# A change to a kernel

A Trainium2 kernel in raw Bass. Each change is traced through the code before it is run; then its result is given, and at the end why.

## The inputs

The reference program's inputs, by name, type and shape:

~~~text
x: float32 [2, 1024, 256]
ctx_768: float32 [2, 154, 192]
L0_attn_Wq: float32 [256, 256]
L0_attn_bq: float32 [256]
L0_attn_Wk: float32 [256, 256]
L0_attn_bk: float32 [256]
L0_attn_Wv: float32 [256, 256]
L0_attn_bv: float32 [256]
L0_attn_Wf: float32 [256, 256]
L0_attn_bf: float32 [256]
L0_xattn_Wq: float32 [256, 256]
L0_xattn_bq: float32 [256]
L0_xattn_Wk: float32 [192, 256]
L0_xattn_bk: float32 [256]
L0_xattn_Wv: float32 [192, 256]
L0_xattn_bv: float32 [256]
L0_xattn_Wo: float32 [256, 256]
L0_xattn_bo: float32 [256]
L0_ffn_router_w: float32 [256, 8]
L0_ffn_w1: float32 [8, 256, 704]
L0_ffn_v1: float32 [8, 256, 704]
L0_ffn_w2: float32 [8, 704, 256]
L0_ffn_bias: float32 [256]
L1_attn_W_qkv: float32 [256, 768]
L1_attn_b_qkv: float32 [768]
L1_attn_W_out: float32 [256, 256]
L1_attn_b_out: float32 [256]
L1_xattn_wq: float32 [256, 256]
L1_xattn_bq: float32 [256]
L1_xattn_wk: float32 [192, 256]
L1_xattn_bk: float32 [256]
L1_xattn_wv: float32 [192, 256]
L1_xattn_bv: float32 [256]
L1_xattn_wo: float32 [256, 256]
L1_xattn_bo: float32 [256]
L1_ffn_g1: float32 [256]
L1_ffn_Wq: float32 [256, 256]
L1_ffn_Wdkv: float32 [256, 128]
L1_ffn_Wuk: float32 [128, 256]
L1_ffn_Wuv: float32 [128, 256]
L1_ffn_Wo: float32 [256, 256]
L1_ffn_g2: float32 [256]
L1_ffn_gate_w: float32 [256, 8]
L1_ffn_w1: float32 [8, 256, 512]
L1_ffn_w2: float32 [8, 512, 256]
~~~

## The kernel

This version passes the check below. Parts that the changes do not touch are left out, as marked.

~~~python
from contextlib import ExitStack
import numpy as np
import concourse.bass as bass
from concourse import mybir
F32 = mybir.dt.float32
BF16 = mybir.dt.bfloat16
I32 = mybir.dt.int32
U32 = mybir.dt.uint32
ACT = mybir.ActivationFunctionType
ALU = mybir.AluOpType
AX = mybir.AxisListType
ds = bass.ds
P = 128
NB, S, D = 2, 1024, 256
T = NB * S
NT = T // P
TPB = S // P
DC = D // P
H, HD = 16, 16
HG = 4
SC, CW = 154, 192
NX = 8
F0, F1 = 704, 512
NTILE = 2 * T // P + NX
NSLOT = NTILE * P
QSCALE = 1.0 / float(np.sqrt(HD))
NEG = -1e30
CLAMP = 10000.0
PART_Q = (0, 1, 2, 0, 1, 0)
PART_K = (0, 0, 0, 1, 1, 2)
STK = 16 * len(PART_Q)
FIRST_MAX = 2
NPLACE = 4
LAST_STAGE = 99
def wait(eng, sem, value, start=0):
    if isinstance(value, int) and value <= 0:
        return
    eng.wait_ge(sem, start + value)
def hold(eng, sem, value, marker):
    eng.wait_ge(sem, value)
    eng.sem_inc(marker, 1)
def attention_units(mode, keys):
    units = []
    for qb in range(TPB):
        if keys < S:
            units.append((qb, (0, 1, 2, 3), 0, keys))
            continue
        lo = qb * P if mode == "bwd" else 0
        hi = (qb + 1) * P if mode in ("fwd", "causal") else keys
        if hi - lo <= 512:
            units += [(qb, (0, 1), lo, hi - lo), (qb, (2, 3), lo, hi - lo)]
        else:
            units += [(qb, (h,), lo, hi - lo) for h in range(HG)]
    return units
def attention_steps(mode, keys):
    steps = []
    for qh in range(2):
        blocks = range(-(-keys // P))
        if mode == "bwd":
            blocks = [b for b in reversed(blocks) if b >= 4 * qh]
        elif mode in ("fwd", "causal"):
            blocks = [b for b in blocks if b < 4 * qh + 4]
        blocks = list(blocks)
        for kb in blocks:
            c0, c1, diag = 0, 512, None
            d = kb - 4 * qh
            if mode in ("fwd", "causal") and d >= 0:
                c0, diag = d * P, d * P
            if mode == "bwd" and d < 4:
                c1, diag = (d + 1) * P, d * P
            steps.append((qh, kb, min(kb * P, keys - P), c0, c1, diag, kb == blocks[0], kb == blocks[-1]))
    return steps
def block_events(n_steps, half_end, n_units, first, lag, before):
    events, given, copied = [], 0, None
    span = max(1, n_steps - 2 - first)
    def values(k):
        nonlocal copied
        old, k = k < lag, (before if k < lag else 0) + k - lag
        if k < 0:
            return
        events.append(("PV", k, old))
        if old and k == before - 1:
            events.append(("OC", 1, old))
            copied = (1, old)
        elif not old and k == half_end:
            events.append(("OC", 0, old))
            copied = (0, old)
    for k in range(n_steps):
        due = min(n_units, -(-n_units * max(0, k + 1 - first) // span))
        units = [("A", u) for u in range(given, due)]
        given = due
        early = (len(units) + 1) // 2
        if k == 0:
            values(k)
        events += [("ST", k, 0)] + units[0:1] + [("ST", k, 1)] + units[1:early]
        if n_units and k == n_steps - 2:
            events += [("MT",), ("MS",)]
        if k > 0:
            values(k)
        units = units[early:]
        events += [("ST", k, 2)] + units[0:1] + [("ST", k, 3), ("CL", k)]
        if copied is not None:
            events += [("OT",) + copied] + units[1:] + [("ON",) + copied]
            copied = None
        else:
            events += units[1:]
    assert given == n_units
    return events
class Attention:
    def __init__(self, name, modes, keys, alibi, clip, q_scr, k_scr, vx):
        self.name, self.modes, self.keys = name, modes, keys
        self.alibi, self.clip = alibi, clip
        self.q_scr, self.k_scr, self.vx = q_scr, k_scr, vx
        self.kblocks = (keys + P - 1) // P
        self.mrow = STK + (6 if alibi else 0)
        self.units = [attention_units(m, keys) for m in modes]
        self.steps = [attention_steps(m, keys) for m in modes]
        self.nu = [len(u) for u in self.units]
        self.ns = [len(s) for s in self.steps]
        self.n_prob = 4
        self.lag = 2
        self.events = []
        for slot in range(2):
            ends = {k: s[0] for k, s in enumerate(self.steps[slot]) if s[7] and k + 1 < self.ns[slot]}
            (half_end,) = ends
            first = FIRST_MAX if keys == S else 0
            self.events.append([block_events(self.ns[slot], half_end, n, first, self.lag, before)
                                for n, before in ((self.nu[1 - slot], self.ns[1 - slot]), (0, self.ns[1 - slot]),
                                                  (self.nu[1 - slot], 0))])
        self.last = [("PV", self.ns[1] - n, True) for n in range(self.lag, 0, -1)] + \
                    [("OC", 1, True), ("OT", 1, True), ("ON", 1, True)]
        self.loads = 9 + (2 if alibi else 0)
    def part(self, slot, k):
        return (k + (self.ns[0] if slot else 0)) % self.n_prob
    def unit(self, slot, i, k):
        return i * (self.nu[0] + self.nu[1]) + (self.nu[0] if slot else 0) + k
    def step(self, slot, i, k):
        return i * (self.ns[0] + self.ns[1]) + (self.ns[0] if slot else 0) + k
def build_decoder(nc, a, out):
    stack = ExitStack()
    with stack:
        words = 52900
        arena = stack.enter_context(nc.sbuf_tensor("arena", [P, words], F32))
        psum = stack.enter_context(nc.psum_tensor("psum", [P, 8 * 512], F32))
        bank = [psum[:, 512 * n:512 * n + 512] for n in range(8)]
        sems = {}
        def sem(name):
            if name not in sems:
                sems[name] = stack.enter_context(nc.semaphore(name))
            return sems[name]
        top = [0]
        def take(n):
            top[0] += n
            assert top[0] <= words, top[0]
            return arena[:, top[0] - n:top[0]]
        x_tok = take(NT * D).rearrange("p (t d) -> p t d", t=NT)
        ident = take(P)
        identb = take(P // 2).bitcast(BF16)
        mask_right = take(P // 2).bitcast(BF16)
        mask_left = take(P // 2).bitcast(BF16)
        lower = take(P // 2).bitcast(BF16)
        onesb = take(P // 2).bitcast(BF16)
        pick_max = take(P // 2).bitcast(BF16)
        minus_clamp = take(1)
        eps_col = take(1)
        halves = take(16)
        expert_rank = take(NT * NX).rearrange("p (t e) -> p t e", t=NT)
        slot_i = take(2 * NT).bitcast(I32).rearrange("p (k t) -> p k t", k=2)
        gate_w = take(2 * NT).rearrange("p (k t) -> p k t", k=2)
        tile_expert = take(NTILE).bitcast(I32)
        tile_no = take(NTILE)
        wslots = [take(2576) for _ in range(2)]
        tok_base = top[0]
        o_tok = take(NT * D)
        ats_base = top[0]
        ats = take(TPB * D).rearrange("p (t d) -> p t d", t=TPB)
        att = take(TPB * D).rearrange("p (t c q) -> p t c q", t=TPB, c=DC)
        w2_low = arena[:, tok_base:top[0]]
        r_tok = take(TPB * D).rearrange("p (t d) -> p t d", t=TPB)
        xts_flat = take(DC * S)
        xts = xts_flat.rearrange("p (c t) -> p c t", c=DC)
        xb_base = top[0]
        xb = take(2 * 512).rearrange("p (s t d) -> p s t d", s=2, t=2)
        exp_base = top[0] - TPB * D - DC * S - 2 * 512
        route_base = top[0]
        u_f = take(2 * 512).rearrange("p (s t) -> p s t", s=2)
        parts = take(2 * 768).bitcast(BF16).rearrange("p (s k t) -> p s k t", s=2, k=3)
        mv = take(TPB * 2 * 2).rearrange("p (n t k) -> p n t k", n=2, t=TPB)
        bst = take(TPB * 2 * 6).rearrange("p (n t k) -> p n t k", n=2, t=TPB)
        rstd = take(TPB * 2).rearrange("p (n t) -> p n t", n=2)
        ptmp = take(4)
        h_tok = ats
        lat = att.rearrange("p t c q -> p (t c q)")[:, 0:S]
        w2_high = take(2 * NX * D)
        att_base = top[0]
        stk = [[take(HG * S // 2).bitcast(BF16).rearrange("p (h t) -> p h t", h=HG) for _ in range(2)]
               for _ in range(2)]
        rest_base = top[0]
        prob = take(2 * HG * 512).rearrange("p (s h q) -> p s h q", s=2, h=HG)
        v_st = [take(TPB * HG * 32).rearrange("p (k h w) -> p k h w", k=TPB, h=HG) for _ in range(2)]
        stack_words = HG * S // 2
        floor_t = take(HG * 512).rearrange("p (h q) -> p h q", h=HG)
        clipped = take(2 * 512).rearrange("p (s q) -> p s q", s=2)
        o_sb = take(512)
        mstat = take(2 * 32).rearrange("p (s m) -> p s m", s=2)
        m_f = take(P)
        m_parts = take(3 * P // 2).bitcast(BF16).rearrange("p (k q) -> p k q", k=3)
        orec = take(16)
        v_base = top[0]
        v_tok = take(NT * D)
        q_all = [arena[:, at0:at0 + 4 * stack_words].bitcast(BF16).rearrange("p (i h t) -> p i h t", i=2 * NB, h=HG)
                 for at0 in (att_base, ats_base)]
        assert ats_base + 4 * stack_words <= top[0] and 4 * stack_words == 4 * TPB * D
        kx_words = 2 * NB * HG * SC // 2
        k_all = [v_tok[:, 1024 + n * kx_words:1024 + (n + 1) * kx_words].bitcast(BF16)
                 .rearrange("p (i h t) -> p i h t", i=2 * NB, h=HG) for n in range(2)]
        places = w2_high[:, 0:NPLACE * 768].bitcast(BF16).rearrange("p (s k t) -> p s k t", s=NPLACE, k=3)
        rest = arena[:, rest_base:rest_base + NPLACE * 512].rearrange("p (s t) -> p s t", s=NPLACE)
        zeros = ats.rearrange("p t d -> p (t d)")[:, 0:NSLOT // TPB * D // P]
        wu_all = arena[:, att_base:att_base + NX * DC * 2 * F0]
        assert att_base + NX * DC * 2 * F0 <= words
        gathered = arena[:, att_base:att_base + 2 * NT * D].rearrange("p (k t d) -> p k t d", k=2, t=NT)
        scr = {}
        def dram(name, shape, dt=F32):
            return nc.dram_tensor(name, shape, dt, kind="Internal").ap()
        q_scr = dram("q_parts", (2, 2, NB, 3 * 64, S), BF16)
        k_scr = dram("k_parts", (2, 2, NB, 3 * 64, S), BF16)
        kx_scr = [dram(f"kx_parts{n}", (2, 2, NB, 3 * 64, SC), BF16) for n in range(2)]
        vx_scr = [dram(f"vx{n}", (P, 4, 4, 64)) for n in range(2)]
        xs_scr = dram("slot_rows", (NSLOT, D))
        ys_scr = dram("slot_out", (NSLOT, D))
        stage_done = sem("stage_done")
        stages = []
        def weight_slot(n):
            w = wslots[n % 2]
            return w
        wdefs = []
        def weights(*items):
            w, at, views, loads = wslots[len(wdefs) % 2], 0, [], []
            for kind, src in items:
                if kind == "mat":
                    rows, cols = src.shape
                    c = (rows + P - 1) // P
                    v = w[:, at:at + c * cols].rearrange("p (c n) -> p c n", c=c)
                    at += c * cols
                    if rows % P:
                        for k in range(c):
                            n = min(P, rows - k * P)
                            loads.append((v[0:n, k, :], src[k * P:k * P + n, :]))
                    else:
                        loads.append((v, src.rearrange("(c p) n -> p c n", p=P)))
                elif kind == "row":
                    v = w[:, at:at + D]
                    at += D
                    loads.append((v, src.partition_broadcast(P)))
                else:
                    v = w[:, at:at + DC]
                    at += DC
                    loads.append((v, src.rearrange("(c p) -> p c", p=P)))
                views.append(v)
            assert at <= 2576, at
            wdefs.append(loads)
            return views
        def load_weights(sp, n):
            if n < len(wdefs):
                for dst, src in wdefs[n]:
                    sp.dma_start(dst, src, allow_slow_non_contiguous=True).then_inc(sem(f"weights{n}"), 16)
        def weights_ready(eng, n):
            eng.wait_ge(sem(f"weights{n}"), 16 * len(wdefs[n]))
        def setup_pool(pool):
            c0 = sem("const_base")
            nc.gpsimd.memset(ident, 0.0)
            nc.gpsimd.memset(lower, 1.0)
            nc.gpsimd.memset(onesb, 1.0)
            nc.gpsimd.memset(halves, -0.5)
# ... lines 276 to 299 left out
        def setup_sp(sp):
            load_weights(sp, 0)
        def load_inputs(sp):
            load_context_rows(sp)
            sp.dma_start(x_tok, a["x"].rearrange("b (t p) d -> p (b t) d", p=P)).then_inc(sem("x_loaded"), 16)
        def zero_slots(sp):
            sp.wait_ge(sem("const_base"), 1)
            rows = NSLOT // TPB
            for n in range(TPB):
                sp.dma_start(xs_scr[n * rows:(n + 1) * rows, :].rearrange("(p r) d -> p (r d)", p=P),
                             zeros).then_inc(sem("slots_zeroed"), 16)
        stages.append(("setup", {"pool": setup_pool, "sp": setup_sp}))
        def load_queries(sp, at, s, i):
            if not (isinstance(i, int) and i == 0):
                sp.wait_ge(sem(f"att_ld{s}"), 48 * i)
            row = 0
            for n in (3, 2, 1):
                sp.dma_start(q_all[s][row:row + 16 * n, ds(i, 1)].rearrange("p o h t -> p (o h) t"),
                             at.q_scr[s].rearrange("j b (k d h) t -> (j b) (k d) h t", k=3, h=HG)[ds(i, 1), 0:16 * n]
                             .rearrange("o d h t -> (o d) h t")).then_inc(sem(f"att_ld{s}"), 16)
                row += 16 * n
# ... lines 321 to 337 left out
        def load_ones(sp, at):
            for s in range(2):
                sp.dma_start(stk[s][1][at.mrow:at.mrow + 3, :, :], a["ones"][0:3, :, :]).then_inc(sem("att_ones"), 16)
        def load_first(sp, at):
            if at.keys < S:
                load_queries(sp, at, 0, 0)
            else:
                load_group(sp, at, 0, 0)
        def token_stage(name, wn, source, norm, rms, outs, w, x_out=True, rows_out=False, final=False,
                        extra_sp=None, extra_late=False, following=None):
            def t(n):
                return sem(f"tok_{n}")
# ... lines 350 to 374 left out
            def load_xt(sp, b):
                sp.dma_start(xts, a["xT"][:, b * S:(b + 1) * S].rearrange("(c p) t -> p c t", p=P))\
                    .then_inc(t("xt_in"), 16)
# ... lines 378 to 463 left out
            def gather_rows(pool, b, u):
                rows_in = sem(f"{name}_rows{u // 2}")
                if b and u % 2 == 0:
                    pool.wait_ge(rows_in, 64 * b)
                n = b * TPB + u
                for k in range(2):
                    nc.gpsimd.indirect_dma_start(
                        out=gathered[:, k, n, :], out_offset=None, in_=ys_scr,
                        in_offset=bass.IndirectOffsetOnAxis(ap=slot_i[:, k, n:n + 1].bitcast(U32), axis=0))\
                        .then_inc(rows_in, 16)
            def pool_third(pool, b, n):
                s = n % NPLACE
                pool.wait_ge(t("second"), b * nqk + n + 1)
                nc.gpsimd.tensor_tensor(places[:, s, 2, :], rest[:, s, :], places[:, s, 1, :],
                                        ALU.subtract).then_inc(t("third"), 1)
            def pool_norm(pool, b, p):
                if not norm:
                    return
                hold(pool, t("mv"), b * TPB + 2 * p + 2, t("held_pool"))
                nc.gpsimd.tensor_scalar(rstd[:, 0, 2 * p:2 * p + 2], mv[:, 0, 2 * p:2 * p + 2, 1], 1e-5, None,
                                        ALU.add).then_inc(t("pool_n"), 1)
                pool.wait_ge(t("pool_n"), b * 2 * n_pairs + 2 * p + 1)
                nc.gpsimd.tensor_tensor(rstd[:, 0, 2 * p:2 * p + 2], rstd[:, 0, 2 * p:2 * p + 2],
                                        halves[:, 0:2], ALU.pow).then_inc(t("pool_n"), 1)
# ... lines 488 to 502 left out
            def act_second(act, b, n):
                s = n % NPLACE
                act.wait_ge(t("rest_u"), b * nqk + n + 1)
                nc.scalar.activation(places[:, s, 1, :], rest[:, s, :], ACT.Copy).then_inc(t("second"), 1)
            def act_prog(act):
# ... lines 508 to 511 left out
                with act.Fori(0, NB) as b:
                    def stage_rows(p):
                        nc.scalar.activation(
                            ats[:, 2 * p:2 * p + 2, :].rearrange("p u (g w) -> p u g w", g=4),
                            o_tok.rearrange("p (g n) -> p g n", g=4)[:, :, ds(b * (TPB * 64) + p * 128, 128)]
                            .rearrange("p g (u w) -> p u g w", u=2), ACT.Copy).then_inc(t("ats"), 1)
# ... lines 518 to 540 left out
                    for half in range(2):
# ... lines 542 to 549 left out
                        for k, _ in half_work[half] if nw else ():
# ... lines 551 to 555 left out
                            elif k in qk_no:
# ... lines 557 to 562 left out
                                if kind == "qk" and o[2] is not None:
                                    nc.scalar.activation(places[:, s, 0, :], bank[6 + k % 2][:, :], ACT.Identity,
                                                         bias=o[2][:, f:f + 1]).then_inc(t("first"), 1)
                                else:
                                    nc.scalar.activation(places[:, s, 0, :], bank[6 + k % 2][:, :], ACT.Copy)\
                                        .then_inc(t("first"), 1)
                            if waiting is not None:
                                act_second(act, b, waiting)
# ... lines 571 to 578 left out
                    def tra(p):
                        for u in (2 * p, 2 * p + 1):
                            if u == 2 * p:
                                pe.wait_ge(t("ats"), b * n_pairs + p + 1)
                                pe.wait_ge(t("att"), 2 + b * n_pairs + p - 1)
                            for c in range(DC):
                                at = (u % 2) * D + c * P
                                last = nc.tensor.transpose(bank[p % 2][:, at:at + P], ats[:, u, c * P:c * P + P],
                                                           ident)
                        last.then_inc(t("tra_ps"), 1)
                    def prj(p):
                        pe.wait_ge(t("att"), 2 + b * n_pairs + p + 1)
                        pe.wait_ge(t("r"), 2 + b * n_pairs + p - 1)
                        for u in (2 * p, 2 * p + 1):
                            for c in range(DC):
                                last = nc.tensor.matmul(bank[2 + p % 2][:, (u % 2) * D:(u % 2) * D + D],
                                                        att[:, u, c, :], wo[:, c, :],
                                                        start=(c == 0), stop=(c == DC - 1))
                        last.then_inc(t("prj_ps"), 1)
# ... lines 598 to 699 left out
                    def moments(p, n, src, ready, value, done):
                        dve.wait_ge(ready, value)
                        for u in (2 * p, 2 * p + 1):
                            nc.vector.bn_stats(bst[:, n, u, :], src[:, u, :]).then_inc(t(f"st{n}"), 1)
                        for u in (2 * p, 2 * p + 1):
                            hold(dve, t(f"st{n}"), b * TPB + u + 1, t("held_dve"))
                            nc.vector.bn_aggr(mv[:, n, u, :], bst[:, n, u, :]).then_inc(t(done), 1)
                    def norm_rows(p):
                        if source == "comb":
                            dve.wait_ge(t("root"), b * n_pairs + p + 1)
                            nc.vector.reciprocal(rstd[:, 0, 2 * p:2 * p + 2], rstd[:, 0, 2 * p:2 * p + 2])\
                                .then_inc(t("inverse"), 1)
                            dve.wait_ge(t("inverse"), b * n_pairs + p + 1)
                        else:
                            dve.wait_ge(t("pool_n"), b * 2 * n_pairs + 2 * p + 2)
                        for u in (2 * p, 2 * p + 1):
                            nc.vector.tensor_scalar(r_tok[:, u, :], r_tok[:, u, :], mv[:, 0, u, 0:1],
                                                    rstd[:, 0, u:u + 1], ALU.subtract, ALU.mult)\
                                .then_inc(t("xs"), 1)
                    def rms_rows(p):
                        dve.wait_ge(t("pool_r"), b * 4 * n_pairs + 4 * p + 4)
                        if p == 0:
                            if source == "proj":
                                dve.wait_ge(t("tra_ps"), 1 + (b + 1) * n_pairs)
                        for u in (2 * p, 2 * p + 1):
                            nc.vector.scalar_tensor_tensor(out=h_tok[:, u, :], in0=r_tok[:, u, :],
                                                           scalar=rstd[:, 1, u:u + 1], in1=rms,
                                                           op0=ALU.mult, op1=ALU.mult).then_inc(t("h"), 1)
# ... lines 728 to 746 left out
            def dve_unit(dve, b, k, kind, o, f, half):
# ... lines 748 to 753 left out
                if kind in ("qk", "klat"):
                    n = qk_no[k]
                    s = n % NPLACE
                    dve.wait_ge(t("work_ps"), 1 + b * nw + k + 1)
                    dve.wait_ge(t("first"), b * nqk + n + 1)
                    dve.wait_ge(t("third"), b * nqk + n + 1)
                    bias = o[2] if kind == "qk" else None
# ... lines 761 to 783 left out
            def pool_wrapped(pool):
                pool.sem_inc(t("pool_x"), 1)
                if nqk:
                    pool.sem_inc(t("third"), NPLACE)
                pool_prog(pool)
# ... lines 789 to 793 left out
        def load_context_rows(sp):
            ct = o_tok[:, 2048:2048 + 2 * NB * SC].rearrange("p (c t) -> p c t", c=2)
            for c, n in enumerate((P, CW - P)):
                sp.dma_start(ct[0:n, c, :], a["ctxT"][c * P:c * P + n, :]).then_inc(sem("ctx_in"), 16)
        def context_stage(name, wn, following):
# ... lines 799 to 802 left out
            def t(n):
                return sem(f"ctx_{n}")
# ... lines 805 to 842 left out
            def act_prog(act):
                for n in range(len(kunits)):
                    s = n % 2
                    act.wait_ge(t("u"), n + 1)
                    wait(act, t(f"scr{s}"), (n // 2) * 64)
                    nc.scalar.activation(parts[:, s, 0, 0:n_tok], u_f[:, s, 0:n_tok], ACT.Copy).then_inc(t("first"), 1)
                    act.wait_ge(t("rest"), n + 1)
                    nc.scalar.activation(parts[:, s, 1, 0:n_tok], u_f[:, s, 0:n_tok], ACT.Copy).then_inc(t("second"), 1)
            def pool_prog(pool):
                for n in range(len(kunits)):
                    s = n % 2
                    pool.wait_ge(t("second"), n + 1)
                    nc.gpsimd.tensor_tensor(parts[:, s, 2, 0:n_tok], u_f[:, s, 0:n_tok], parts[:, s, 1, 0:n_tok],
                                            ALU.subtract).then_inc(t("third"), 1)
            def dve_prog(dve):
                weights_ready(dve, wn)
                nc.vector.memset(vx_t, 0.0).then_inc(t("zero"), 1)
                for n, (l, f) in enumerate(kunits):
# ... lines 861 to 863 left out
                    nc.vector.tensor_scalar(u_f[:, s, 0:n_tok], bank[s][:, 0:n_tok], w_ctx[l]["bk"][:, f:f + 1], None,
                                            ALU.add).then_inc(t("u"), 1)
                    dve.wait_ge(t("first"), n + 1)
                    nc.vector.tensor_tensor(u_f[:, s, 0:n_tok], u_f[:, s, 0:n_tok], parts[:, s, 0, 0:n_tok],
                                            ALU.subtract).then_inc(t("rest"), 1)
# ... lines 869 to 877 left out
        def add_bias(pool, n, row):
            weights_ready(pool, n)
            pool.wait_ge(sem("x_loaded"), 16)
            for p in range(0, NT, 4):
                nc.gpsimd.tensor_tensor(x_tok[:, p:p + 4, :], x_tok[:, p:p + 4, :],
                                        row.unsqueeze(1).to_broadcast([P, 4, D]), ALU.add)\
                    .then_inc(sem("bias_added"), 1)
# ... lines 885 to 897 left out
        def context_loaded(eng, n):
            eng.wait_ge(sem(f"context{n}"), 16 * 15)
        def attention_stage(at, bias=None, extra_sp=None):
            def t(n):
                return sem(f"att_{n}")
# ... lines 903 to 910 left out
            def q_rows(s, i, row0, row1, h, lo, hi):
                if resident:
                    return q_all[s][row0:row1, ds(i, 1), h, lo:hi].rearrange("p o t -> p (o t)")
                return stk[s][0][row0:row1, h, lo:hi]
            def k_rows(s, i, row0, row1, h, lo, hi):
                if resident:
                    return k_all[s][row0:row1, ds(i, 1), h, lo:hi].rearrange("p o t -> p (o t)")
                return stk[s][1][row0:row1, h, lo:hi]
            def load_max(sp, s, i):
                sp.wait_ge(t("m_parts"), 2 * i + s + 1)
                for n in range(3):
                    q = q_all[s][:, ds(i, 1)].rearrange("p o h t -> p (o h) t") if resident else stk[s][0]
                    sp.dma_start(q[at.mrow + n:at.mrow + n + 1, :, :].rearrange("o h (b q) -> o (h b) q", q=P),
                                 m_parts[0:32, n, :]).then_inc(t(f"mld{s}"), 16)
# ... lines 925 to 955 left out
            def stage_values(s, i):
                src = v_tok[:, ds(i * (vtiles * 64) + s * (2 * NB * vtiles * 64), vtiles * 64)]
                nc.gpsimd.tensor_copy(v_st[s][:, 0:vtiles, :, 0:HD],
                                      src.rearrange("p (k h w) -> p k h w", k=vtiles, h=HG)).then_inc(t("vs"), 1)
# ... lines 960 to 1004 left out
            def pe_scores(pe, s, i, k, hh):
                qh, kb, key0, c0, c1, diag, first, last_ = at.steps[s][k]
                u = at.step(s, i, k) * HG + hh
                par = hh % 2
# ... lines 1009 to 1032 left out
            def pe_values(pe, s, i, k):
                qh, kb, key0, c0, c1, diag, first, last_ = at.steps[s][k]
                n = at.step(s, i, k)
                place = at.part(s, k)
                if k == 0:
                    pe.wait_ge(t("vs"), 2 * i + s + 1)
                if first:
                    wait(pe, t("o_sb"), (2 * i + s) * 2 + qh, 1)
                if at.clip:
# ... lines 1042 to 1044 left out
                for hh in range(HG):
                    last = nc.tensor.matmul(bank[6][32 * hh:32 * hh + 32, c0:c1], v_st[s][:, kb, hh, :],
                                            probs[place][:, hh, c0:c1], start=first, stop=last_)
                last.then_inc(t("pv"), 1)
            def group_of(s, i, old):
                return (s, i) if not old else ((0, i) if s else (1, i - 1))
# ... lines 1051 to 1072 left out
            def each_block(run):
                eng, block, prologue = run
                prologue(eng)
                block(eng, at.events[0][2], 0, 0, 1, 0, 1)
                with eng.Fori(0, 3) as i:
                    block(eng, at.events[1][0], 1, i, 0, i + 1, 3 + 6 * i)
                    block(eng, at.events[0][0], 0, i + 1, 1, i + 1, 6 + 6 * i)
                block(eng, at.events[1][1], 1, 3, None, None, 21)
                block(eng, at.last, 0, 4, None, None, 23)
            def pe_prog(pe):
                def prologue(pe):
                    if resident:
                        context_loaded(pe, at.vx)
                    for k in range(at.nu[0]):
                        pe_max(pe, 0, 0, k)
                    if not resident:
                        pe.wait_ge(t("ones"), 32)
                    pe_events(pe, [("MT",)], None, None, 0, 0, 0)
                each_block((pe, pe_events, prologue))
            def act_events(act, ev, s, i, s2, i2, t0):
                for e in ev:
                    if e[0] != "ST":
                        continue
                    k, hh = e[1], e[2]
                    qh, kb, key0, c0, c1, diag, first, last_ = at.steps[s][k]
                    n = at.step(s, i, k)
                    if at.clip and kb == 0 and hh == 0:
# ... lines 1100 to 1112 left out
            def act_prog(act):
                act.sem_inc(t("p"), 2)
                if at.clip:
                    act.sem_inc(t("fl"), 2)
                each_block((act, act_events, lambda act: None))
            def dve_max(dve, s, i, k):
# ... lines 1119 to 1129 left out
                dst = mstat[:, s, :].rearrange("p (h b) -> p h b", h=HG)[:, heads[0]:heads[-1] + 1, qb]
                nc.vector.tensor_reduce(dst, src, AX.X, ALU.max).then_inc(t("a_max"), 1)
            def dve_events(dve, ev, s, i, s2, i2, t0):
                use = 0
                for e in ev:
                    if e[0] == "A":
                        dve_max(dve, s2, i2, e[1])
                    elif e[0] == "CL" and at.clip:
                        k = e[1]
                        qh, kb, key0, c0, c1, diag, first, last_ = at.steps[s][k]
                        n = at.step(s, i, k)
                        place = probs[at.part(s, k)]
# ... lines 1142 to 1144 left out
                        nc.vector.scalar_tensor_tensor(out=place, in0=place,
                                                       scalar=1.0, in1=floors[qh],
                                                       op0=ALU.min, op1=ALU.max).then_inc(t("clip"), 1)
                    elif e[0] == "OC":
                        so, io = group_of(s, i, e[2])
# ... lines 1150 to 1153 left out
                    elif e[0] == "MS":
# ... lines 1155 to 1157 left out
                        if at.clip:
                            nc.vector.tensor_scalar(m_f[0:32, :], bank[7][0:32, 0:P], -CLAMP / QSCALE,
                                                    CLAMP / QSCALE, ALU.max, ALU.min)\
                                .then_inc(t("m_step"), 1)
                            dve.wait_ge(t("m_step"), MS * g + 1)
# ... lines 1163 to 1193 left out
            MS = 5 if at.clip else 4
            def mld_before(g, i2, s2):
                return 48 * (i2 + 1) if s2 else 48 * i2
            def dve_prog(dve):
                dve.sem_inc(t("a_max"), 2)
                dve.sem_inc(t("o_sb"), 1)
                dve.sem_inc(t("clip"), nkb + 1)
                def prologue(dve):
                    for k in range(at.nu[0]):
                        dve_max(dve, 0, 0, k)
                    dve_events(dve, [("MS",)], None, None, 0, 0, 0)
                each_block((dve, dve_events, prologue))
            def pe_wrapped(pe):
                pe.sem_inc(t("pv"), at.n_prob)
                pe_prog(pe)
# ... lines 1209 to 1211 left out
        def routing_stage(name, rows, soft_all, extra_sp=None):
            def t(n):
                return sem(f"route_{n}")
            def tile_of(n, k=NX):
                return scratch[:, n * NT * NX:n * NT * NX + NT * k].rearrange("p (t e) -> p t e", t=NT)
# ... lines 1217 to 1226 left out
            def over_e(v):
                return v.unsqueeze(2).to_broadcast([P, NT, NX])
            def dve_prog(dve):
                done = [0]
                def then(ins):
                    done[0] += 1
                    ins.then_inc(t("step"), 1)
                    dve.wait_ge(t("step"), done[0])
                V = nc.vector
                for src, m, oh in ((lg, m1, oh1), (lg2, m2, oh2)):
                    then(V.tensor_reduce(m, src, AX.X, ALU.max))
                    then(V.tensor_tensor(tmp, src, over_e(m), ALU.is_equal))
                    then(V.tensor_tensor(tmp, tmp, expert_rank, ALU.mult))
                    then(V.tensor_reduce(mr, tmp, AX.X, ALU.max))
                    then(V.tensor_tensor(oh, expert_rank, over_e(mr), ALU.is_equal))
                    if oh is oh1:
# ... lines 1243 to 1279 left out
            def pe_prog(pe):
                pe.wait_ge(t("oh"), 1)
                nc.tensor.matmul(bank[0][:, 0:P], onesb, ohb, start=True, stop=True)
                nc.tensor.matmul(bank[0][:, P:2 * P], lower, ohb, start=True, stop=True).then_inc(t("rank_ps"), 1)
            def act_prog(act):
                for n, v in enumerate(([ex] if soft_all else []) + [e2]):
                    act.wait_ge(t("ex_in"), n + 1)
                    nc.scalar.activation(v, v, ACT.Exp).then_inc(t("ex_out"), 1)
            def pool_prog(pool):
                pool.wait_ge(t("slots"), 1)
                for k in range(2):
                    for n in range(NT):
                        nc.gpsimd.indirect_dma_start(
                            out=xs_scr, out_offset=bass.IndirectOffsetOnAxis(ap=slot_i[:, k, n:n + 1].bitcast(U32), axis=0),
                            in_=rows[:, n, :], in_offset=None).then_inc(sem(f"{name}_scattered"), 16)
                pool.wait_ge(sem(f"{name}_scattered"), 16 * 2 * NT)
# ... lines 1296 to 1300 left out
            def t(n):
                return sem(f"experts_{n}")
# ... lines 1303 to 1307 left out
            def buf(n):
                at[0] += n
                return arena[:, at[0] - n:at[0]]
# ... lines 1311 to 1317 left out
            def sp_load(sp, n, s):
                sp.dma_start(xin[:, s, :], xs_scr[ds(n * P, P), :]).then_inc(t(f"in{s}"), 16)
            def sp_store(sp, n, s):
                sp.wait_ge(t("y"), 1 + n + 1)
                sp.dma_start(ys_scr[ds(n * P, P), :], yo[:, s, :]).then_inc(t(f"st{s}"), 16)
# ... lines 1323 to 1325 left out
                def next_load(n, s):
                    sp.wait_ge(t("xT_ps"), n + 1)
                    sp_load(sp, n + 2, s)
# ... lines 1329 to 1342 left out
            def pe_xt(pe, n, s, n2):
                pe.wait_ge(t(f"in{s}"), 16 * (n2 + 1))
                wait(pe, t("xT"), n)
                for c in range(DC):
                    last = nc.tensor.transpose(bank[6][:, c * P:c * P + P], xin[:, s, c * P:c * P + P], ident)
                last.then_inc(t("xT_ps"), 1)
# ... lines 1349 to 1362 left out
            def pe_ht(pe, n):
                pe.wait_ge(t(h_ready), n + 1)
                wait(pe, t("hT"), n)
                for f in range(nf):
                    last = nc.tensor.transpose(bank[4 + f // 4][0:fw[f], (f % 4) * P:(f % 4) * P + P],
                                               hs[:, f * P:f * P + fw[f]], ident)
                last.then_inc(t("hT_ps"), 1)
            def pe_down(pe, n, s):
                e = pe.value_load(tile_expert[0:1, ds(n, 1)], min_val=0, max_val=NX - 1)
                pe.wait_ge(t("hT"), n + 1)
                wait(pe, t("y"), n, 1)
                for f in range(nf):
                    last = nc.tensor.matmul(bank[7][:, 0:D], hT[0:fw[f], s, f, :],
                                            w2[f][0:fw[f], ds(e, 1), :].rearrange("p o d -> p (o d)"),
                                            start=(f == 0), stop=(f == nf - 1))
                last.then_inc(t("y_ps"), 1)
# ... lines 1379 to 1399 left out
            def act_xt(act, n, s):
                act.wait_ge(t("xT_ps"), n + 1)
                wait(act, t("up"), (n - 1) * up)
                nc.scalar.activation(xT[:, s, :, :].rearrange("p c q -> p (c q)"), bank[6][:, 0:D], ACT.Copy)\
                    .then_inc(t("xT"), 1)
            def act_hidden(act, n):
                act.wait_ge(t("up"), n * up + 1)
                if gated:
                    wait(act, t(h_ready), n)
                    nc.scalar.activation(gl.rearrange("p (h f) -> p h f", h=nh),
                                         psum[:, 0:1024].rearrange("p (h f) -> p h f", h=2)[:, :, 0:half],
                                         ACT.Gelu).then_inc(t("g"), 1)
                else:
                    wait(act, t("hT_ps"), n)
                    nc.scalar.activation(hs, bank[0][:, 0:F], ACT.Silu).then_inc(t(h_ready), 1)
            def act_out(act, n, s, n2):
                act.wait_ge(t("y_ps"), 1 + n + 1)
                wait(act, t(f"st{s}"), 16 * n2, 1)
                nc.scalar.activation(yo[:, s, :], bank[7][:, 0:D], ACT.Copy).then_inc(t("y"), 1)
# ... lines 1419 to 1451 left out
            def dve_prog(dve):
                dve_tile(dve, 0, 0)
                with dve.Fori(0, NTILE // 2 - 1) as i:
                    dve_tile(dve, 2 * i + 1, 1)
                    dve_tile(dve, 2 * i + 2, 0)
                dve_tile(dve, NTILE - 1, 1)
# ... lines 1458 to 1462 left out
        W = {}
# ... lines 1464 to 1498 left out
        def up_weights0(sp):
            for e in range(NX):
                for w, src in enumerate((g("L0_ffn_w1"), g("L0_ffn_v1"))):
                    sp.dma_start(wu0[:, e, :, w, :], src[e].rearrange("(c p) f -> p c f", p=P)).then_inc(sem("up0"), 16)
            down_weights0(sp, (4, 5))
        def down_weights0(sp, chunks):
            for n in chunks:
                r = min(P, F0 - n * P)
                sp.dma_start(w2_0[n][0:r, :, :], g("L0_ffn_w2")[:, n * P:n * P + r, :].rearrange("e p d -> p e d"))\
                    .then_inc(sem("down0"), 16)
        def weights1(sp):
            for e in range(NX):
                sp.dma_start(wu1[:, e, :, 0, :], g("L1_ffn_w1")[e].rearrange("(c p) f -> p c f", p=P))\
                    .then_inc(sem("up1"), 16)
            for n in range(4):
                sp.dma_start(w2_1[n], g("L1_ffn_w2")[:, n * P:n * P + P, :].rearrange("e p d -> p e d"))\
                    .then_inc(sem("down1"), 16)
        def weights0_wait(pe):
            pe.wait_ge(sem("up0"), 16 * 2 * NX)
            pe.wait_ge(sem("down0"), 16 * 6)
        def weights1_wait(pe):
            pe.wait_ge(sem("up1"), 16 * NX)
            pe.wait_ge(sem("down1"), 16 * 4)
# ... lines 1522 to 1578 left out
        def _(sp):
            run(sp, "sp")
            if LAST_STAGE < len(stages) + 1 and out is not None and stages[-1][0] != "t7":
                sp.drain().then_inc(stage_done, 1)
                sp.wait_ge(stage_done, 5 * len(stages))
                sp.dma_start(out.rearrange("b (t p) d -> p (b t) d", p=P), x_tok).then_inc(sem("dbg"), 16)
                sp.wait_ge(sem("dbg"), 16)
        @block.tensor
        def _(pe):
            run(pe, "pe")
            if stages[-1][0] != "t7":
                pe.drain().then_inc(stage_done, 1)
        @block.scalar
        def _(act):
            run(act, "act")
            if stages[-1][0] != "t7":
                act.drain().then_inc(stage_done, 1)
        @block.vector
        def _(dve):
            run(dve, "dve")
            if stages[-1][0] != "t7":
                dve.drain().then_inc(stage_done, 1)
        @block.gpsimd
        def _(pool):
            run(pool, "pool")
            if stages[-1][0] != "t7":
                pool.drain().then_inc(stage_done, 1)
NAMES = ['L0_attn_Wq', 'L0_attn_bq', 'L0_attn_Wk', 'L0_attn_bk', 'L0_attn_Wv', 'L0_attn_bv', 'L0_attn_Wf', 'L0_attn_bf',
# ... lines 1607 to 1611 left out
QK_NAMES = ('L0_attn_Wq', 'L0_attn_bq', 'L0_attn_Wk', 'L0_attn_bk', 'L0_xattn_Wq', 'L0_xattn_bq', 'L0_xattn_Wk',
            'L0_xattn_bk', 'L1_xattn_wq', 'L1_xattn_bq', 'L1_xattn_wk', 'L1_xattn_bk', 'L1_ffn_Wq', 'L1_ffn_Wuk')
def heads_inside(w):
    return np.ascontiguousarray(w.reshape(w.shape[:-1] + (-1, HG, HD)).swapaxes(-1, -2).reshape(w.shape))
# ... lines 1616 to 1630 left out
def kernel(**inputs):
# ... lines 1632 to 1646 left out
    aps = {name: nc.dram_tensor(f"in_{name}", v.shape, mybir.dt.from_np(v.dtype), kind="ExternalInput").ap()
           for name, v in arrays.items()}
    out = nc.dram_tensor("out", (NB, S, D), F32, kind="ExternalOutput").ap()
# ... lines 1650 to 1653 left out
~~~

## The check

Each version is built for the chip and then run in the instruction-level simulator with its race detector on. The run must end, and the outputs must be finite and agree with the reference within bounds. A version can fail by a data race, a semaphore race, a deadlock, NaN or inf, wrong values, a read of memory that it has not written, or a refusal by the build. The simulator fills memory that was never written with NaN and refuses most reads of bytes that still belong to an earlier tile.

## Change 1, to the kernel above

~~~diff
--- before.py
+++ after.py
@@ -72,7 +72,7 @@
     return steps
 def block_events(n_steps, half_end, n_units, first, lag, before):
     events, given, copied = [], 0, None
-    span = max(1, n_steps - 2 - first)
+    span = max(1, n_steps - 1 - first)
     def values(k):
         nonlocal copied
         old, k = k < lag, (before if k < lag else 0) + k - lag
~~~

### Trace

1. The diff has one hunk, in `block_events`: `span` goes from `n_steps - 2 - first` to `n_steps - 1 - first`. It touches only the trip `k` at which each `("A", u)` event is placed in the list that PE, ACT and DVE replay. Through these events it touches `t("a_max")`, `mstat`, bank 7 and the MT/MS pair. No shape, space or operand changes.

2. Does the builder still accept the list? `due = min(n_units, -(-n_units * max(0, k + 1 - first) // span))` reaches `n_units` when `k + 1 - first = span`, which is now k = n_steps-2. That trip exists, so `assert given == n_units` holds. With `n_units` 0, `due` stays 0 and the guarded MT is not emitted. The build closes here.

3. Lists for keys = S in directional modes. fwd has 4 + 8 = 12 steps and bwd 8 + 4 = 12. fwd units: qb 0..3 have widths 128..512, giving 2 each, and qb 4..7 are wider, giving 4 each: 8 + 16 = 24. bwd is the mirror, also 24. `first` is 2.
 Old span 8: k=1 gives 0, k=2 gives 3, k=5 gives 12, k=9 gives 24. At k=10, the MT trip, `units` is empty.
 New span 9: k=2 gives ceil(24/9) = 3, k=5 gives ceil(96/9) = 11, k=9 gives ceil(192/9) = 22, k=10 gives 24. Units 22 and 23 now fall in trip 10.

4. The order in trip 10: `early = (2 + 1) // 2 = 1`. The list is ST(10,0), A22, ST(10,1), nothing from `units[1:1]`, then MT, MS, PV, then `units = units[1:]`, ST(10,2), A23. So MT and MS precede A23. Before the change every A preceded MT.

5. Other sizes. Full mode with keys = S: 16 steps, 8 x 4 = 32 units, new span 13; k=13 gives ceil(384/13) = 30, k=14 gives 32. Two units again, one after MT. Keys = 154: 2 blocks by 2 halves = 4 steps, 8 units, `first` 0, new span 3; k=0 gives 3, k=1 gives 6, k=2 gives 8. A6 stands before MT and A7 after. Both shapes have the inversion.

6. What does MT need? `dve_max` ends with `tensor_reduce(dst, src, AX.X, ALU.max).then_inc(t("a_max"), 1)` and writes one piece of `mstat` per unit. MS reads `bank[7][0:32, 0:P]` into `m_f[0:32, :]`: the 32 columns of one slot of `mstat` (4 heads by 8 query blocks) arrive as 32 partitions. MT is thus the PE transposition of all 32 columns of one slot of `mstat`, A23's columns included. MT's own lines in `pe_events` are left out.

7. Could MT's wait cover only the A events already met? In the prologue, PE runs `pe_max(pe, 0, 0, k)` for all `at.nu[0]` units and then `pe_events(pe, [("MT",)], None, None, 0, 0, 0)`. That list has no A event, yet MT must await the last DVE reduction. A semaphore target must therefore come from `s2, i2`, as a count over the whole group, such as `at.unit` plus `nu` and the 2 that DVE adds initially. The same code serves MT inside a block.

8. First block: `block(eng, at.events[0][2], 0, 0, 1, 0, 1)`, so s2 = 1, i2 = 0. With 24 units per slot, `a_max` must reach 2 + 24 + 24 = 50. At MT, DVE can have done A0..A22 of slot 1: 2 + 24 + 23 = 49.
 PE is at MT; the product for A23 stands behind it in PE's program. DVE's reduction for A23 stands behind MS, which needs MT's output in bank 7. The Trainium skill gives each engine its own instruction stream, joined to the others only by semaphores, so neither stream can step over its wait. The circle is PE MT -> DVE A23 -> PE A23 / DVE MS -> PE MT.

9. Could a different engine raise `a_max`? The printed increments are DVE's initial 2 and the reduction in `dve_max`. No other engine supplies the fiftieth. The circle stays closed.

10. ST, PV, OC, OT and ON keep their order, and the `probs` rotation through `at.part` depends on step numbers only. They add no fault.

11. Forecast: the last unit's row maximum is placed after the event that consumes all maxima, in every attention shape computed, from the first block. A whole-group wait, inferred from the prologue's call, makes this a deadlock on every schedule. If the unseen MT wait were weaker, stale `mstat` columns would give a race or wrong maxima, a less likely reading.

Verdict before the run: it deadlocks (chance of passing: 3 in 100).

### Result

The version deadlocked.

~~~text
DeadlockException: Deadlock detected!
simulate(): machine quiescent with 7 timeline(s) still parked — deadlock:
  Core 0: DVE waits for PE, PE waits for DVE.
  The program has branches, so an instruction said to be still to come may never run.
  Core 0: DVE is stuck at I-16122 (EventSemaphore, just before kernel.py:1167): att_t_ps (Sem160) is 2 and must be >= 3. PE I-2260 (Matmult, kernel.py:1063) would add 1, but comes 1 instruction after I-2259, where PE is stuck; 57 more instructions would add to it.
  Core 0: PE is stuck at I-2259 (EventSemaphore, just before kernel.py:1063): att_a_max (Sem157) is 49 and must be >= 50. DVE I-16134 (TensorReduce, kernel.py:1131) would add 1, but comes 7 instructions after I-16122, where DVE is stuck; 340 more instructions would add to it.
  Core 0: PL is stuck at I-23170 (FusedRegOps, just before kernel.py:958): att_pv (Sem156) is 12 and must be >= 16. PE I-2265 (Matmult, kernel.py:1046) would add 1, but comes 5 instructions after I-2259, where PE is stuck; 187 more instructions would add to it.
  Core 0: ACT is stuck at I-11979 (Activation, kernel.py:1111): att_st_ps (Sem129) is 42 and must be >= 43. PE I-2268 (Matmult, kernel.py:1031) would add 1, but comes 7 instructions after I-2259, where PE is stuck; 725 more instructions would add to it.
  Core 0: SP is stuck at I-228 (DMACopy, kernel.py:923): att_m_parts (Sem124) is 1 and must be >= 2. DVE I-16132 (TensorTensor, kernel.py:1179) would add 1, but comes 6 instructions after I-16122, where DVE is stuck; 18 more instructions would add to it.
~~~

## Trying a fix

Step 8 found this circle: PE I-2259 holds at att_a_max 49 of 50, while the fiftieth, DVE I-16134, stands behind I-16122, awaiting att_t_ps 3 from PE I-2260. The new `span` permits it; the repair must emit MT and MS after trip `n_steps - 2`'s last unit.

~~~diff
--- before.py
+++ after.py
@@ -94,6 +94,4 @@
             values(k)
         events += [("ST", k, 0)] + units[0:1] + [("ST", k, 1)] + units[1:early]
-        if n_units and k == n_steps - 2:
-            events += [("MT",), ("MS",)]
         if k > 0:
             values(k)
@@ -105,4 +103,6 @@
         else:
             events += units[1:]
+        if n_units and k == n_steps - 2:
+            events += [("MT",), ("MS",)]
     assert given == n_units
     return events
~~~

With span 9, A23 now precedes MT on PE and MS on DVE, so `a_max` can reach 50; the 13 and 3 spans also finish by trip `n_steps - 2`. MT keeps its trip and its order against OT, so the `t_ps` totals stay. Only PV, two ST and CL now precede the pair. The remaining risk is a left-out wait that relied on MT preceding PV or CL; that looks unlikely. Chance of passing: 90 in 100.

The patched version passed the check.

The run confirms that the moved pair ends the deadlock and that no left-out wait needed MT before PV or CL; the patched version was not run on a chip. The patch cures the fault and keeps the new `span`. In the replayed list MT and MS now stand behind that trip's PV, last two ST and CL. SP's load of `m_parts` waits on DVE's work after MT.

## Why change 1 failed

An event that waits for a whole group must not stand ahead of the group's last item on an engine that the item still needs, and neither must an event that waits for that one. Here MT stood ahead of A23 on PE, and MS stood ahead of it on DVE. Before the change, the shorter `span` gave out all units by trip `n_steps - 3`, one trip ahead of MT and MS. A chip would hang too (not run): the Trainium skill's overview page says each engine has its own instruction stream, joined only by semaphores, and neither stream can pass its wait.

The trace in hindsight. The forecast was right, by the real cause. Steps 4 and 8 decided it, and both hold: the order in trip 10, and 2 + 24 + 23 = 49 against a needed 50. Step 7 inferred MT's whole-group wait from the prologue, since the lines of `pe_events` are left out; the message settles it, and with it the weaker-wait alternative in step 11. Step 8's wait of MS on MT also rested on left-out lines; the stall on `att_t_ps` confirms it. Step 5's other sizes were not shown failing, since the run stopped in the first block; the patched version ends with the pair behind the last unit in those shapes too.

To carry over. When a change alters how work is spread over a replayed event list, compute the trip that emits the last item. Check that on no engine which the item needs does it stand behind the event that waits for the whole group, or behind a wait for that event.
